# A change to a kernel

A Trainium2 kernel in raw Bass. Each change is traced through the code before it is run; then its result is given, and at the end why.

## The inputs

From the reference program:

~~~python
kernel_name = 'mk_flamingo_gated_d2_seqx_r8_1d5e99'
~~~

The reference program's inputs, by name, type and shape:

~~~text
x: float32 [64, 64, 128]
ctx_1024: float32 [64, 64, 128]
mask_BxS2_bk0: bool [64, 64]
g_xattn: float32 [2]
g_ffn: float32 [2]
L0_xattn_ln_x_g: float32 [128]
L0_xattn_ln_x_b: float32 [128]
L0_xattn_ln_l_g: float32 [128]
L0_xattn_ln_l_b: float32 [128]
L0_xattn_q_gamma: float32 [64]
L0_xattn_k_gamma: float32 [64]
L0_xattn_W_q: float32 [128, 128]
L0_xattn_W_kv: float32 [128, 256]
L0_xattn_W_out: float32 [128, 128]
L0_xattn_b_out: float32 [128]
L0_ffn_norm_g: float32 [128]
L0_ffn_norm_b: float32 [128]
L0_ffn_slot_g: float32 [128]
L0_ffn_slot_b: float32 [128]
L0_ffn_scale: float32 [1]
L0_ffn_slot_embeds: float32 [16, 64, 128]
L0_ffn_Wg: float32 [16, 128, 256]
L0_ffn_bg: float32 [16, 256]
L0_ffn_Wu: float32 [16, 128, 256]
L0_ffn_bu: float32 [16, 256]
L0_ffn_Wd: float32 [16, 256, 128]
L0_ffn_bd: float32 [16, 128]
L1_xattn_gamma_media: float32 [128]
L1_xattn_beta_media: float32 [128]
L1_xattn_gamma_lat: float32 [128]
L1_xattn_beta_lat: float32 [128]
L1_xattn_Wq: float32 [128, 1024]
L1_xattn_bq: float32 [1024]
L1_xattn_Wkv: float32 [128, 2048]
L1_xattn_bkv: float32 [2048]
L1_xattn_Wo: float32 [1024, 128]
L1_xattn_bo: float32 [128]
L1_ffn_router_w: float32 [8, 128]
L1_ffn_w_gate: float32 [8, 256, 128]
L1_ffn_w_up: float32 [8, 256, 128]
L1_ffn_w_down: float32 [8, 128, 256]
~~~

## The kernel

This version passes the check below. Parts that the changes do not touch are left out, as marked.

~~~python
from contextlib import ExitStack
import concourse.bass as bass
from concourse import mybir
F32 = mybir.dt.float32
F32R = mybir.dt.float32r
U8 = mybir.dt.uint8
U32 = mybir.dt.uint32
ALU = mybir.AluOpType
ACT = mybir.ActivationFunctionType
AX = mybir.AxisListType
P = 128
BATCHES = 64
SEQ = 64
D = 128
PAIRS = BATCHES // 2
OB = 8
OP = OB // 2
OT = OB * SEQ
OCTETS = BATCHES // OB
# ... lines 20 to 22 left out
def need(eng, sem, count):
    if isinstance(count, int) and count <= 0:
        return
    eng.wait_ge(sem, count)
# ... lines 27 to 34 left out
def has_core(o):
    return not (isinstance(o, int) and o < 0)
def has_head(o):
    return not (isinstance(o, int) and o >= OCTETS - 1)
def column(vector):
    return vector.rearrange("(d a) -> d a", a=1)
def all_rows(vector):
    return vector.partition_broadcast(P)
def over(ap, n, at):
    ap = ap.unsqueeze(at)
# ... lines 45 to 50 stand in the diff
        sb = self.sb(keep)
        self.x = sb("x", [P, PAIRS, D])
        self.bn = sb("x_bn", [P, PAIRS, 6])
        self.stats = sb("x_stats", [P, PAIRS, 2])
        self.inv = sb("x_inv", [P, PAIRS])
        self.cstats = sb("ctx_stats", [P, PAIRS, 2])
        self.cinv = sb("ctx_inv", [P, PAIRS])
        self.ident = sb("ident", [P, P])
        self.gates = sb("gates", [P, 4])
        self.stored = keep.enter_context(nc.semaphore("out_stored"))
    def sb(self, ctx):
        def make(name, shape, dt=F32):
            return ctx.enter_context(self.nc.sbuf_tensor(name, shape, dt))
        return make
    def bank(self, ctx, name, shape=None, banks=1):
        shape = shape or [P, 512 * banks]
        return ctx.enter_context(self.nc.psum_tensor(name, shape, F32))
# ... lines 68 to 77 left out
def product3(pe, out, stationary, moving, start=True, stop=True, **more):
    pe.matmul(out, stationary[0], moving[0], start=start, stop=False, **more)
    pe.matmul(out, stationary[0], moving[1], start=False, stop=False, **more)
    return pe.matmul(out, stationary[1], moving[0], start=False, stop=stop, **more)
def tokens(ap):
    return ap.rearrange("(p b) n d -> (b n) p d", b=2)
def stage_start(c):
    nc, ins = c.nc, c.ins
    with ExitStack() as ctx:
        sb, sem = c.sb(ctx), c.sem(ctx)
# ... lines 88 to 92 left out
        def _(sp):
# ... lines 94 to 96 left out
            for g in range(4):
                src = ins["g_ffn" if g % 2 else "g_xattn"][g // 2:g // 2 + 1]
                sp.dma_start(graw[:, g:g + 1], src.partition_broadcast(P)).then_inc(gate_loaded, 16)
        @block.gpsimd
        def _(pool):
            pool.memset(c.ident[:], 0.0).then_inc(zeroed, 1)
# ... lines 103 to 115 left out
def stage_attention0(c):
    nc, ins = c.nc, c.ins
    HEADS, DH = 2, 64
    with ExitStack() as ctx:
        sb, sem = c.sb(ctx), c.sem(ctx)
# ... lines 121 to 131 left out
        bias = sb("mask_bias", [P, BATCHES * SEQ], F32R)
        ones = sb("ones_row0", [P, P], F32R)
        xh, ch = sb("x_hat0", [P, OP, D]), sb("ctx_hat0", [P, OP, D])
# ... lines 135 to 148 left out
        fresh = sb("x_fresh0", [P, OP, D])
        bn = sb("bn_a", [P, OP, 6])
        X, K = c.bank(ctx, "psX", [P, OB, P], 2), c.bank(ctx, "psK", [P, OB // 2, 2 * D], 2)
        S, T = c.bank(ctx, "psS", [P, OB, P], 2), c.bank(ctx, "psT", [P, OB, P], 2)
# ... lines 153 to 156 left out
        s = {n: sem("a_" + n) for n in names.split()}
# ... lines 158 to 206 left out
        def _(dve):
# ... lines 208 to 221 left out
            def finish(o):
                need(dve, s["out_proj"], o + 1)
                need(dve, s["x_biased"], o + 1)
                xo = c.x[:, bass.ds(4 * o, OP), :]
                dve.scalar_tensor_tensor(fresh[:], T[:, 0:OP, :], c.gates[:, 0:1], xo, ALU.mult, ALU.add
                                         ).then_inc(s["x_new"], 1)
                keep_fresh(c, dve, o, fresh, bn, s["x_new"], s["bn"])
# ... lines 229 to 290 left out
        def _(act):
# ... lines 292 to 297 left out
            def body(o, par):
                h = o + 1
                if has_head(o):
# ... lines 301 to 303 left out
                    act.activation(kvin[:, :, SEQ:P], X[:, OP:OB, :].rearrange("p t (b n) -> p (t b) n", b=2),
                                   ACT.Identity, bias=cols[:, 3:4], scale=cols[:, 2:3]).then_inc(s["kv_in"], 1)
                    act.activation(lat[:], X[:, OP:OB, :], ACT.Identity, bias=cols[:, 3:4], scale=cols[:, 2:3]
                                   ).then_inc(s["kv_in"], 1)
                    act.activation(kvin[:, :, 0:SEQ], X[:, 0:OP, :].rearrange("p t (b n) -> p (t b) n", b=2),
                                   ACT.Identity, bias=cols[:, 1:2], scale=cols[:, 0:1]).then_inc(s["kv_in"], 1)
                if has_core(o):
                    for g in range(2):
                        r = half_of(g)
                        need(act, s["shifted"], 2 * o + g + 1)
                        act.activation(pr[:, r, :], pr[:, r, :], ACT.Exp).then_inc(s["exped"], 1)
                if has_head(o):
# ... lines 316 to 319 left out
                    act.copy(kv[1 - par][:, 0:OB // 2, :], K[:]).then_inc(s["kv_copied"], 1)
# ... lines 321 to 323 left out
                    act.copy(q[:], X[:, 0:OP, :]).then_inc(s["q_copied"], 1)
                if has_head(o):
                    need(act, s["kv_proj"], 2 * h + 2)
                    act.copy(kv[1 - par][:, OB // 2:OB, :], K[:]).then_inc(s["kv_copied"], 1)
                if has_core(o):
                    need(act, s["pt"], o + 1)
                    need(act, s["av"], o)
                    for g in range(2):
                        act.copy(pT[:, half_of(g), :], T[:, half_of(g), :]).then_inc(s["probsT"], 1)
# ... lines 333 to 337 left out
                if has_core(o):
# ... lines 339 to 341 left out
                    act.copy(oT[DH:P, :, :], S[DH:P, :, SEQ:P]).then_inc(s["oT_ready"], 1)
                if has_head(o):
                    need(act, s["kt"], h + 1)
                    need(act, s["sim"], 2 * (h - 1))
                    act.activation(kT[1 - par][:], X[:], ACT.Identity, scale=gam[:, 1:2]).then_inc(s["kT_ready"], 1)
# ... lines 347 to 356 left out
        def _(pe):
            pe.wait_ge(s["wq_loaded"], 48)
            def body(o, par):
                h = o + 1
                if has_head(o):
# ... lines 362 to 368 left out
                    last.then_inc(s["tx"], 1)
                if has_core(o):
                    need(pe, s["kT_ready"], o + 1)
                    need(pe, s["qT_ready"], o + 1)
                    if isinstance(o, int) and o == 0:
                        pe.wait_ge(s["ones_ready"], 3)
# ... lines 375 to 414 left out
                if has_head(o):
# ... lines 416 to 422 left out
                    for p in range(OP):
                        last = pe.transpose(K[:, p // 2, (p % 2) * D:(p % 2 + 1) * D], qn[:, p, :], c.ident[:])
                    last.then_inc(s["qt"], 1)
            walk(pe, body)
def stage_experts0(c):
    nc, ins = c.nc, c.ins
    E, F = 16, 2 * P
# ... lines 430 to 444 stand in the diff
        bcol = sb("b_cols", [P, 2, EH])
        ng, nb = sb("norm_g", [P, D]), sb("norm_b", [P, D])
# ... lines 447 to 461 stand in the diff
        eo = [sb(f"expert_out{i}", [P, OP, D]) for i in range(2)]
        fresh, bn = sb("x_fresh1", [P, OP, D]), sb("bn_b", [P, OP, 6])
        G = [c.bank(ctx, f"psG{i}") for i in range(2)]
        U = [c.bank(ctx, f"psU{i}") for i in range(2)]
        OUT, DN = c.bank(ctx, "psOut", [P, OP, D]), c.bank(ctx, "psDown", [P, OP, D])
# ... lines 467 to 477 stand in the diff
        work = gel[0][:, 0:2 * PAIRS].rearrange("p (a t) -> p a t", a=2)
        sbn = gel[1][:, 0:6 * CH].rearrange("p (t n) -> p t n", n=6)
        se_raw = hid[0][:].rearrange("p a (b d) -> p (a b) d", d=D)
        se_hat = hid[1][:].rearrange("p a (b d) -> p (a b) d", d=D)
# ... lines 482 to 487 stand in the diff
                         .rearrange("(c p) d -> p c d", p=P)).then_inc(s["slots_loaded"], 16)
            for n, name in enumerate(("slot_g", "slot_b")):
                sp.dma_start(slot_cols[:, n:n + 1], column(ins["L0_ffn_" + name])).then_inc(s["vecs_loaded"], 16)
            sp.dma_start(slot_cols[:, 2:3], all_rows(ins["L0_ffn_scale"])).then_inc(s["vecs_loaded"], 16)
            sp.dma_start(ng[:], all_rows(ins["L0_ffn_norm_g"])).then_inc(s["vecs_loaded"], 16)
            sp.dma_start(nb[:], all_rows(ins["L0_ffn_norm_b"])).then_inc(s["vecs_loaded"], 16)
            for n, name in enumerate(("bg", "bu")):
                sp.dma_start(b_rows[:, n, :], ins["L0_ffn_" + name].rearrange("e (h f) -> (e h) f", h=2)
                             ).then_inc(s["rows_loaded"], 16)
            sp.dma_start(wg_raw[:], ins["L0_ffn_Wg"].rearrange("e d f -> d e f")).then_inc(s["wg_loaded"], 16)
            sp.dma_start(wu_raw[:], ins["L0_ffn_Wu"].rearrange("e d f -> d e f")).then_inc(s["wu_loaded"], 16)
            sp.dma_start(wd[:], ins["L0_ffn_Wd"].rearrange("e (h f) o -> f e h o", h=2)).then_inc(s["wd_loaded"], 16)
            for e in range(2):
                sp.dma_start(bd[e * SEQ:(e + 1) * SEQ, :, :],
                             ins["L0_ffn_bd"].rearrange("(c e) d -> e c d", e=2)[e].partition_broadcast(SEQ)
# ... lines 503 to 514 stand in the diff
                        need(pool, s["tx"], o)
                        t = xn[1 - par]
# ... lines 517 to 524 stand in the diff
        @block.vector
        def _(dve):
            x_stats(c, dve, s["aggr"])
            dve.wait_ge(s["slots_loaded"], 16)
            for t in range(CH):
                dve.bn_stats(sbn[:, t, :], se_raw[:, t, :]).then_inc(s["slot_bn"], 1)
            for t in range(CH):
                dve.wait_ge(s["slot_bn"], t + 1)
                dve.bn_aggr(sst[:, t, :], sbn[:, t, :]).then_inc(s["slot_aggr"], 1)
            dve.wait_ge(s["slot_aggr"], CH)
            norm_scales(dve, work, [(c.stats, True), (sst, False)], s["inv_a"])
            dve.wait_ge(s["inv_b"], 2)
            dve.reciprocal(c.inv[:], work[:, 0, 0:PAIRS]).then_inc(s["inv_done"], 1)
            dve.reciprocal(sinv[:], work[:, 1, 0:CH]).then_inc(s["inv_done"], 1)
            dve.wait_ge(s["inv_done"], 2)
            for t in range(CH):
                dve.tensor_scalar(se_hat[:, t, :], se_raw[:, t, :], sst[:, t, 0:1], sinv[:, t:t + 1],
                                  ALU.subtract, ALU.mult).then_inc(s["slot_hat"], 1)
            dve.wait_ge(s["b_t"], 1)
            dve.tensor_copy(bcol[:], DN[:, 0, 0:2 * EH]).then_inc(s["b_ready"], 1)
# ... lines 545 to 553 stand in the diff
                q = 4 * k + 2 * e + half
                need(dve, s["up"], q + 1)
                need(dve, s["gelu"], q + 1)
                need(dve, s["down"], 2 * k)
                dve.scalar_tensor_tensor(hid[e][:, half, :], U[half][:], bcol[:, 1, 4 * ch + 2 * e + half:][:, 0:1],
                                         gel[half][:], ALU.add, ALU.mult).then_inc(s["hidden"], 1)
            def expert_out(k, g, ch):
                need(dve, s["down"], 2 * k + g + 1)
# ... lines 562 to 594 stand in the diff
                            t = 4 * (o + 1) + p
# ... lines 596 to 604 stand in the diff
                        need(dve, s["up"], 4 * k)
                        for b in range(2):
                            hi, lo = (sl[i][n][:].rearrange("p e (t b) n -> p e t b n", b=2)[:, :, :, b, :] for n in (0, 1))
# ... lines 608 to 643 stand in the diff
                act.wait_ge(s["inv_a"], n + 1)
                act.activation(work[:, n, 0:wide], work[:, n, 0:wide], ACT.Sqrt).then_inc(s["inv_b"], 1)
            act.wait_ge(s["slot_gb"], 1)
            act.wait_ge(s["slot_tx"], 1)
            act.activation(se_T, M[:].rearrange("p a n -> p (a n)"), ACT.Identity, bias=slot_gb[:, 1:2],
                           scale=slot_gb[:, 0:1]).then_inc(s["slot_T"], 1)
# ... lines 650 to 658 stand in the diff
                q = 4 * k + 2 * e + half
                need(act, s["gate"], q + 1)
# ... lines 661 to 685 stand in the diff
                        need(act, s["sl_lo"], k)
                        for b in range(2):
# ... lines 688 to 708 stand in the diff
            pe.wait_ge(s["rows_loaded"], 32)
            for n in range(2):
                last = pe.transpose(DN[:, 0, n * EH:(n + 1) * EH], b_rows[:, n, :], c.ident[0:EH, 0:EH])
            last.then_inc(s["b_t"], 1)
            pe.wait_ge(s["slot_hat"], CH)
            for t in range(CH):
                last = pe.transpose(M[:, t // OP, (t % OP) * P:(t % OP + 1) * P], se_hat[:, t, :], c.ident[:])
            last.then_inc(s["slot_tx"], 1)
            pe.wait_ge(s["slot_lo"], 1)
# ... lines 718 to 723 stand in the diff
                need(pe, s["sl_lo"], k + 1)
                x = [sl[ch % 2][n][:, e, :, :].rearrange("p b n -> p (b n)") for n in (0, 1)]
                cols = slice(half * P, (half + 1) * P)
                need(pe, s["gelu"], q - 1)
                product3(pe, G[half][:], [w[:, 2 * ch + e, cols] for w in wg], x).then_inc(s["gate"], 1)
                need(pe, s["hidden"], q - 1)
                product3(pe, U[half][:], [w[:, 2 * ch + e, cols] for w in wu], x).then_inc(s["up"], 1)
            def down(k, g, ch):
                need(pe, s["eo_ready"], 2 * k + g)
                for half in range(2):
                    need(pe, s["hidden"], 4 * k + 3 + half)
                    for j in range(OP):
                        b = OP * g + j
                        for e in range(2):
                            last = pe.matmul(DN[e * SEQ:(e + 1) * SEQ, j, :], hid[e][:, half, b * SEQ:(b + 1) * SEQ],
                                             wd[:, 2 * ch + e, half, :], start=(half == 0 and j == 0), stop=(half == 1),
                                             skip_group_check=True)
                last.then_inc(s["down"], 1)
            def combine(k, g, ch, o=None):
                need(pe, s["eo_ready"], 2 * k + g + 1)
                if g == 0:
                    need(pe, s["ct_ready"], k + 1)
                first = ch == 0 and g == 0
                if first:
# ... lines 748 to 780 stand in the diff
                        need(pe, s["sl_lo"], k + 1)
                        e = eb[i][:].rearrange("p (t b) n -> p t (b n)", b=2)
# ... lines 783 to 836 stand in the diff
    H = 8
    HP = H // 2
    SCALE = float(D) ** -0.5
    with ExitStack() as ctx:
        sb, sem = c.sb(ctx), c.sem(ctx)
# ... lines 842 to 845 left out
        a = [sb(f"A_{n}", [P, H, D], F32R) for n in ("hi", "lo")]
# ... lines 847 to 854 left out
        xh, ch = sb("x_hat2", [P, OP, D]), sb("ctx_hat2", [P, OP, D])
        kvT = [sb(f"kv_inT{i}", [P, OB, P]) for i in range(2)]
        kvN = [sb(f"kv_in2_{i}", [P, OB, D]) for i in range(2)]
        lat = [sb(f"latents_{n}", [P, OB, SEQ], F32R) for n in ("hi", "lo")]
# ... lines 859 to 863 left out
        fresh, bn = sb("x_fresh2", [P, D]), sb("bn_c", [P, 6])
        S = [c.bank(ctx, f"psS{i}", [P, HP, P]) for i in range(2)]
        X = c.bank(ctx, "psX2", [P, OB, P], 2)
        Q, T = c.bank(ctx, "psQ"), c.bank(ctx, "psT2", [P, HP, P])
        Y, O = c.bank(ctx, "psY"), c.bank(ctx, "psO2")
        WX = [(X[:, 0:HP, :], X[:, HP:H, :]), (S[0][:], S[1][:]), (T[:], Q[:].rearrange("p (h d) -> p h d", h=HP))]
# ... lines 870 to 876 left out
        def exists(o, j, back):
            return not isinstance(o, int) or 0 <= OB * o + j - back < BATCHES
# ... lines 879 to 890 left out
        def _(sp):
            sp.dma_start(b_rows[:, 0, :], ins["L1_xattn_bq"].rearrange("(h d) -> h d", h=H)).then_inc(s["rows_loaded"], 16)
            sp.dma_start(b_rows[:, 1, :], ins["L1_xattn_bkv"][H * D:2 * H * D].rearrange("(h d) -> h d", h=H)
                         ).then_inc(s["rows_loaded"], 16)
# ... lines 895 to 904 left out
        def _(pool):
            pool.wait_ge(s["b_ready"], 1)
            pool.tensor_copy(bv_all[:], over(b_cols[:, 1, :], P, 2)).then_inc(s["bv_ready"], 1)
            pool.wait_ge(s["bo_ready"], 1)
            pool.tensor_scalar(gbo[:], bo[:], c.gates[:, 2:3], None, ALU.mult).then_inc(s["gbo_ready"], 1)
            pool.wait_ge(s["gbo_ready"], 1)
            def slot(o, par, j):
                n = o * OB + j
                if exists(o, j, 1):
                    need(pool, s["row_inv"], n)
                    p = pr[(j - 1) % 4]
                    pool.tensor_tensor(p[:], p[:], over(rs[:], P, 2), ALU.mult).then_inc(s["normed"], 1)
                if j == 0 and has_head(o):
                    need(pool, s["x_hat"], o + 2)
                    xo = c.x[:, bass.ds(4 * (o + 1), OP), :]
                    pool.tensor_tensor(xo, xo, over(gbo[:], OP, 1), ALU.add).then_inc(s["x_biased"], 1)
# ... lines 921 to 928 left out
        def _(dve):
# ... lines 930 to 932 left out
            dve.reciprocal(c.inv[:], work[:, 0, :]).then_inc(s["inv_done"], 1)
            dve.wait_ge(s["inv_done"], 1)
            def hats(h):
# ... lines 936 to 940 left out
                last.then_inc(s["x_hat"], 1)
# ... lines 942 to 956 left out
            dve.tensor_copy(a_raw[:], X[:]).then_inc(s["a_raw"], 1)
            dve.wait_ge(s["cq_prod"], 1)
            dve.tensor_scalar(cq[:], Y[:, 0:H], SCALE, None, ALU.mult).then_inc(s["cq_ready"], 1)
            dve.wait_ge(s["a_hi"], 1)
            dve.tensor_tensor(a[1][:], a_raw[:], a[0][:].bitcast(F32), ALU.subtract).then_inc(s["a_lo"], 1)
            dve.wait_ge(s["b_prod"], 1)
            dve.tensor_copy(bh[:], X[:]).then_inc(s["bh_ready"], 1)
# ... lines 964 to 974 left out
                    dve.tensor_tensor(pr[j % 4][:], S[j % 2][:], over(nmax[j % 2][:], P, 2), ALU.add).then_inc(s["shifted"], 1)
# ... lines 976 to 995 left out
        def _(act):
# ... lines 997 to 1002 left out
            def q_out(o, par, h):
# ... lines 1004 to 1006 left out
                act.activation(qT[1 - par][:, :, h, :], Q[:].rearrange("p (b n) -> p b n", b=OB), ACT.Identity,
                               bias=cq[:, h:h + 1], scale=SCALE).then_inc(s["q_ready"], 1)
# ... lines 1009 to 1043 left out
        def _(pe):
# ... lines 1045 to 1049 left out
            for w in range(3):
                for h in range(H):
                    src = wq[:, h, :] if w == 0 else wkv[:, (w - 1) * H + h, :]
# ... lines 1053 to 1132 left out
def stage_experts1(c):
    nc, ins = c.nc, c.ins
    E, HALVES = 8, 2
    WB = E * HALVES // OP
    TAKEN = -3e38
    with ExitStack() as ctx:
        sb, sem = c.sb(ctx), c.sem(ctx)
        raw = [sb(f"w_{n}_raw1", [P, E * HALVES, P]) for n in ("gate", "up", "down")]
        wgu = [[sb(f"w_{n}T_{m}1", [P, E * HALVES, P], F32R) for m in ("hi", "lo")] for n in ("gate", "up")]
        wd = sb("w_downT1", [P, E * HALVES, D])
        r_raw = sb("router_raw", [E, D])
        rw = [sb(f"routerT_{m}", [P, E], F32R) for m in ("hi", "lo")]
        work = sb("inv_work3", [P, 1, PAIRS])
        xh = [sb(f"x_hat3_{i}", [P, OP, D]) for i in range(2)]
        lnT = [sb(f"x_normedT3_{m}", [P, OCTETS, OT], F32R) for m in ("hi", "lo")]
# ... lines 1148 to 1151 left out
        top, first = sb("top", [P, 2, PAIRS]), sb("first", [P, PAIRS])
# ... lines 1153 to 1156 left out
        G = [c.bank(ctx, f"psG3_{i}") for i in range(2)]
        U = [c.bank(ctx, f"psU3_{i}") for i in range(2)]
# ... lines 1159 to 1161 left out
        WX = [G[0], U[0], G[1], U[1]]
# ... lines 1163 to 1191 left out
        def _(dve):
# ... lines 1193 to 1199 left out
            def x_hat(o):
# ... lines 1201 to 1258 left out
            def add(o, e):
# ... lines 1260 to 1282 left out
        def _(act):
# ... lines 1284 to 1296 left out
            for k in range(3 * WB):
                act.wait_ge(s["wt"], k + 1)
                r = slice(k % WB * OP, (k % WB + 1) * OP)
                src = WX[k % 4][:].rearrange("p (a b) -> p a b", b=P)
# ... lines 1301 to 1317 left out
        def _(pe):
# ... lines 1319 to 1360 left out
            def down(o, e):
                q = E * o + e
                need(pe, s["hidden"], 2 * (q + 1))
                if isinstance(o, int) and q < 2:
                    pe.wait_ge(s["copied"], 1)
                need(pe, s["added"], q - 1)
                for t in range(OP):
                    for half in range(HALVES):
                        last = pe.matmul(Y[e % 2][:, t, :], hid[e % 2][:, half, t * P:(t + 1) * P],
                                         wd[:, HALVES * e + half, :], start=(half == 0), stop=(half == 1))
                last.then_inc(s["down"], 1)
# ... lines 1372 to 1388 left out
def keep_fresh(c, dve, o, fresh, bn, made, bn_done):
    need(dve, made, o + 1)
    for p in range(OP):
        dve.bn_stats(bn[:, p, :], fresh[:, p, :]).then_inc(bn_done, 1)
    dve.tensor_scalar(c.x[:, bass.ds(4 * o, OP), :], fresh[:], 1.0, None, ALU.mult)
    need(dve, bn_done, 4 * o + 4)
    dve.tensor_scalar(c.bn[:, bass.ds(4 * o, OP), :], bn[:], 1.0, None, ALU.mult)
# ... lines 1396 to 1408 left out
def kernel(**inputs):
# ... lines 1410 to 1414 left out
    for name, value in inputs.items():
        a = np.ascontiguousarray(value)
        arrays[f"in_{name}"] = a
        ins[name] = nc.dram_tensor(f"in_{name}", a.shape, mybir.dt.from_np(a.dtype), kind="ExternalInput").ap()
# ... lines 1419 to 1422 left out
~~~

## The check

Each version is built for the chip and then run in the instruction-level simulator with its race detector on. The run must end, and the outputs must be finite and agree with the reference within bounds. A version can fail by a data race, a semaphore race, a deadlock, NaN or inf, wrong values, a read of memory that it has not written, or a refusal by the build. The simulator fills memory that was never written with NaN and refuses most reads of bytes that still belong to an earlier tile.

## Change 1, to the kernel above

~~~diff
--- before.py
+++ after.py
@@ -45,6 +45,8 @@
     shape = list(ap.shape)
     shape[at] = n
     return ap.to_broadcast(shape)
+def lined_up(nc):
+    return (nc.sbuf_base + 31) // 32 * 32
 class Chip:
     def __init__(self, nc, ins, out, keep):
         self.nc, self.ins, self.out, self.keep = nc, ins, out, keep
@@ -430,15 +432,17 @@
     CH = E // 2
     EH = 2 * E
     LAST = CH * OCTETS - 1
+    EARLY = ((), (), (), (), (2,), (), (5,), (7,))
+    LATE = ((), (), (0,), (1,), (3,), (4,), (6,), ())
     with ExitStack() as ctx:
         sb, sem = c.sb(ctx), c.sem(ctx)
-        def pair(n):
-            at = (nc.sbuf_base + 31) // 32 * 32
-            return sb(n + "_raw", [P, E, F]), nc.alloc_sbuf_tensor_at(n + "_lo", [P, E, F], F32R, offset=at)
-        wg_raw, a_ = pair("w_gate")
-        wu_raw, b_ = pair("w_up")
-        wg = [sb("w_gate_hi", [P, E, F], F32R)[:], a_[:]]
-        wu = [sb("w_up_hi", [P, E, F], F32R)[:], b_[:]]
+        wg_hi, wu_hi = sb("w_gate_hi", [P, E, F], F32R), sb("w_up_hi", [P, E, F], F32R)
+        wg_at = lined_up(nc)
+        wg_raw = sb("w_gate_raw", [P, E, F])
+        wu_at = lined_up(nc)
+        wu_raw = sb("w_up_raw", [P, E, F])
+        wg = [wg_hi, nc.alloc_sbuf_tensor_at("w_gate_lo", [P, E, F], F32R, offset=wg_at)]
+        wu = [wu_hi, nc.alloc_sbuf_tensor_at("w_up_lo", [P, E, F], F32R, offset=wu_at)]
         wd = sb("w_down", [P, E, 2, D])
         seT = [sb(f"slotsT_{n}", [P, E * SEQ], F32R) for n in ("hi", "lo")]
         bd = sb("b_down", [P, CH, D])
@@ -447,15 +451,20 @@
         slot_cols = sb("slot_cols", [P, 3])
         slot_gb = sb("slot_gb", [P, 2])
         sst, sinv = sb("slot_stats", [P, CH, 2]), sb("slot_inv", [P, CH])
+        ones = sb("ones_col", [P, 1])
         xh = sb("x_hat1", [P, OP, D])
         xn = [sb(f"x_normed1_{i}", [P, OP, D]) for i in range(2)]
-        lnT = [[sb(f"x_normedT_{n}{i}", [P, OT], F32R) for n in ("hi", "lo")] for i in range(2)]
-        ca = [sb(f"combine{i}", [P, OP, E * SEQ]) for i in range(2)]
-        na, ra = sb("neg_max_c", [P, OP]), [sb(f"combine_inv{i}", [P, OP]) for i in range(2)]
+        lnT = [sb(f"x_normedT_{n}", [P, OT], F32R) for n in ("hi", "lo")]
+        raw = sb("logits0", [P, CH, OT])
+        nm = sb("neg_max_d", [P, CH, OB])
+        top = sb("top_over_chunks", [P, OT])
+        mtok, mb = sb("max_c", [P, OP]), sb("max_c_row", [P, OT])
         eb = [sb(f"dispatchT{i}", [P, OB, SEQ]) for i in range(2)]
-        nm, rb = sb("neg_max_d", [P, OB]), sb("dispatch_inv", [P, OB])
+        rb = sb("dispatch_inv", [P, OB])
         dn = sb("dispatch", [P, OP, P])
-        ct = [sb(f"combineT{i}", [P, OP, P]) for i in range(2)]
+        ct = [sb(f"combineT{i}", [P, OP, P]) for i in range(4)]
+        total = sb("combine_sum", [P, OP, P])
+        ra = sb("combine_inv", [P, OP])
         sl = [[sb(f"slots_{n}{i}", [P, 2, OB, SEQ], F32R) for n in ("hi", "lo")] for i in range(2)]
         gel = [sb(f"gelu{i}", [P, OT]) for i in range(2)]
         hid = [sb(f"hidden{i}", [P, 2, OT]) for i in range(2)]
@@ -467,11 +476,12 @@
         M = c.bank(ctx, "psM", [P, 2, 512], 2)
         M0 = M[:, 0, :]
         M1 = M[:, 1, :].rearrange("p (t s) -> p t s", t=OP)
-        names = ("wg_loaded wu_loaded wd_loaded slots_loaded vecs_loaded rows_loaded split_hi split_lo "
+        G0 = G[0][:].rearrange("p (t s) -> p t s", t=OP)
+        names = ("wg_loaded wu_loaded wd_loaded slots_loaded vecs_loaded rows_loaded split_hi split_lo ones_ready "
                  "aggr inv_a inv_b inv_done slot_bn slot_aggr slot_gb slot_hat slot_tx slot_T slot_hi slot_lo b_t b_ready "
-                 "x_hat x_scaled x_normed tx lnT_hi lnT_lo la la_max la_exp la_inv la_gated lb lb_max lb_shifted lb_exp "
-                 "lb_sum lb_inv eb_normed td d_ready ct_t ct_ready sl sl_hi sl_lo gate up gelu hidden down eo_ready "
-                 "combined x_new bn")
+                 "x_hat x_scaled x_normed tx lnT_hi lnT_lo lb lb_max raw top_t mtok mb mb_ready "
+                 "shifted eb_exp eb_sum eb_inv eb_normed td d_ready sl sl_hi sl_lo ct_sub ct_ready ct_summed "
+                 "den den_inv den_gated gate up gelu hidden down eo_ready combined x_new bn")
         s = {n: sem("b_" + n) for n in names.split()}
         block = ctx.enter_context(nc.Block())
         b_rows = eo[0][0:EH, 0:2, :]
@@ -482,6 +492,8 @@
         se_T = hid[0][:].rearrange("p a n -> p (a n)")
         def exists(o, ch, ahead):
             return not isinstance(o, int) or 0 <= CH * o + ch + ahead <= LAST
+        def score_bank(o, n):
+            return M0 if has_core(o) else (M0, M[:, 1, :], G[0][:], G[1][:])[n % 4]
         @block.sync
         def _(sp):
             sp.dma_start(se_raw, ins["L0_ffn_slot_embeds"].rearrange("e s d -> (e s) d")
@@ -503,12 +515,35 @@
                              ).then_inc(s["wd_loaded"], 16)
         @block.gpsimd
         def _(pool):
+            pool.memset(ones[:], 1.0).then_inc(s["ones_ready"], 1)
             pool.wait_ge(s["vecs_loaded"], 16 * 5)
             pool.tensor_scalar(slot_gb[:], slot_cols[:, 0:2], slot_cols[:, 2:3], None, ALU.mult
                                ).then_inc(s["slot_gb"], 1)
+            def shift_combine(o, ch):
+                k = o * CH + ch
+                need(pool, s["mb_ready"], o + 1)
+                need(pool, s["raw"], k + 1)
+                need(pool, s["combined"], 2 * (k - 3))
+                need(pool, s["ct_summed"], 7 * o + ch - 4)
+                pool.tensor_tensor(ct[ch % 4][:].rearrange("p t n -> p (t n)"), raw[:, ch, :], mb[:], ALU.subtract
+                                   ).then_inc(s["ct_sub"], 1)
+            def sum_combine(o, ch):
+                k = o * CH + ch
+                need(pool, s["ct_ready"], k + 1)
+                if ch == 1:
+                    need(pool, s["den"], o)
+                else:
+                    need(pool, s["ct_summed"], 7 * o + ch - 1)
+                pool.tensor_tensor(total[:], ct[0][:] if ch == 1 else total[:], ct[ch % 4][:], ALU.add
+                                   ).then_inc(s["ct_summed"], 1)
             def body(o, par):
                 for ch in range(CH):
                     k = o * CH + ch
+                    if has_core(o):
+                        if ch == 0:
+                            shift_combine(o, 0)
+                        if ch < CH - 1:
+                            shift_combine(o, ch + 1)
                     if ch == 0 and has_head(o):
                         need(pool, s["x_hat"], o + 2)
                         need(pool, s["sl"], 8 * o)
@@ -517,8 +552,11 @@
                         pool.tensor_tensor(t[:], xh[:], over(ng[:], OP, 1), ALU.mult).then_inc(s["x_scaled"], 1)
                         need(pool, s["x_scaled"], o + 2)
                         pool.tensor_tensor(t[:], t[:], over(nb[:], OP, 1), ALU.add).then_inc(s["x_normed"], 1)
+                    if has_core(o):
+                        if ch < CH - 1:
+                            sum_combine(o, ch + 1)
                     if exists(o, ch, 2):
-                        need(pool, s["lb_inv"], k + 3)
+                        need(pool, s["eb_inv"], k + 3)
                         e = eb[ch % 2]
                         pool.tensor_tensor(e[:], e[:], over(rb[:], SEQ, 2), ALU.mult).then_inc(s["eb_normed"], 1)
             walk(pool, body)
@@ -545,9 +583,9 @@
             dve.wait_ge(s["slot_hi"], 1)
             dve.tensor_tensor(seT[1][:], se_T, seT[0][:].bitcast(F32), ALU.subtract).then_inc(s["slot_lo"], 1)
             dve.wait_ge(s["split_hi"], 1)
-            dve.tensor_tensor(wg[1], wg_raw[:], wg[0].bitcast(F32), ALU.subtract).then_inc(s["split_lo"], 1)
+            dve.tensor_tensor(wg[1][:], wg_raw[:], wg[0][:].bitcast(F32), ALU.subtract).then_inc(s["split_lo"], 1)
             dve.wait_ge(s["split_hi"], 2)
-            dve.tensor_tensor(wu[1], wu_raw[:], wu[0].bitcast(F32), ALU.subtract).then_inc(s["split_lo"], 1)
+            dve.tensor_tensor(wu[1][:], wu_raw[:], wu[0][:].bitcast(F32), ALU.subtract).then_inc(s["split_lo"], 1)
             dve.wait_ge(s["split_lo"], 2)
             dve.wait_ge(s["wd_loaded"], 48)
             def hidden(k, e, ch, half):
@@ -562,33 +600,31 @@
                 need(dve, s["combined"], 2 * k + g - 1)
                 dve.tensor_tensor(eo[g][:], DN[:], over(bd[:, ch, :], OP, 1), ALU.add
                                   ).then_inc(s["eo_ready"], 1)
-            def finish(o, par):
+            def column_max(o, n):
+                j = 8 * (o + 1) + n
+                need(dve, s["lb"], j + 1)
+                if n == 1:
+                    need(dve, s["top_t"], o + 1)
+                    need(dve, s["raw"], j)
+                if n > 0:
+                    need(dve, s["lb_max"], j)
+                    dve.tensor_tensor(top[:], raw[:, 0, :] if n == 1 else top[:], score_bank(o, n), ALU.max)
+                dve.tensor_reduce(nm[:, n, :], score_bank(o, n).rearrange("p (b n) -> p b n", b=OB), AX.X, ALU.max,
+                                  negate=True).then_inc(s["lb_max"], 1)
+            def finish(o):
                 need(dve, s["combined"], 2 * CH * (o + 1))
                 need(dve, s["x_normed"], o + 1)
+                need(dve, s["den_gated"], o + 1)
                 for p in range(OP):
-                    last = dve.scalar_tensor_tensor(fresh[:, p, :], OUT[:, p, :], ra[par][:, p:p + 1],
+                    last = dve.scalar_tensor_tensor(fresh[:, p, :], OUT[:, p, :], ra[:, p:p + 1],
                                                     c.x[:, 4 * o + p, :], ALU.mult, ALU.add)
                 last.then_inc(s["x_new"], 1)
-                keep_fresh(c, dve, o, fresh, bn, s["x_new"], s["bn"])
             def body(o, par):
                 for ch in range(CH):
                     k = o * CH + ch
-                    if has_core(o):
-                        hidden(k, 0, ch, 0)
-                        if exists(o, ch, -1):
-                            expert_out(k - 1, 1, (ch - 1) % CH)
-                    if exists(o, ch, 2):
-                        e = eb[ch % 2]
-                        need(dve, s["lb"], k + 3)
-                        scores = M0.rearrange("p (b n) -> p b n", b=OB)
-                        dve.tensor_reduce(nm[:], scores, AX.X, ALU.max, negate=True).then_inc(s["lb_max"], 1)
-                        need(dve, s["lb_max"], k + 3)
-                        need(dve, s["td"], k + 1)
-                        dve.tensor_tensor(e[:], scores, over(nm[:], SEQ, 2), ALU.add).then_inc(s["lb_shifted"], 1)
-                    if has_core(o):
-                        hidden(k, 0, ch, 1)
-                        if ch == 0 and not (isinstance(o, int) and o == 0):
-                            finish(o - 1, 1 - par)
+                    done = ch == 0 and not (isinstance(o, int) and o <= 0)
+                    if has_core(o) and exists(o, ch, -1):
+                        expert_out(k - 1, 1, (ch - 1) % CH)
                     if ch == 0 and has_head(o):
                         need(dve, s["x_normed"], o + 1)
                         for p in range(OP):
@@ -596,9 +632,50 @@
                             last = dve.tensor_scalar(xh[:, p, :], c.x[:, t, :], c.stats[:, t, 0:1],
                                                      c.inv[:, bass.ds(t, 1)], ALU.subtract, ALU.mult)
                         last.then_inc(s["x_hat"], 1)
+                    if has_head(o):
+                        for n in EARLY[ch]:
+                            column_max(o, n)
+                    if has_core(o):
+                        hidden(k, 0, ch, 0)
+                        hidden(k, 0, ch, 1)
+                    if exists(o, ch, 2):
+                        n = (ch + 2) % CH
+                        need(dve, s["raw"], k + 3)
+                        need(dve, s["lb_max"], k + 3)
+                        need(dve, s["td"], k + 1)
+                        dve.tensor_tensor(eb[ch % 2][:], raw[:, n, :].rearrange("p (b n) -> p b n", b=OB),
+                                          over(nm[:, n, :], SEQ, 2), ALU.add).then_inc(s["shifted"], 1)
                     if has_core(o):
                         hidden(k, 1, ch, 0)
                         hidden(k, 1, ch, 1)
+                    if has_head(o):
+                        for n in LATE[ch]:
+                            column_max(o, n)
+                        if ch == 1:
+                            need(dve, s["lnT_hi"], o + 2)
+                            need(dve, s["lb"], 8 * (o + 1))
+                            dve.tensor_tensor(lnT[1][:], G[0][:], lnT[0][:].bitcast(F32), ALU.subtract
+                                              ).then_inc(s["lnT_lo"], 1)
+                        if ch == CH - 1:
+                            need(dve, s["top_t"], o + 2)
+                            need(dve, s["mb"], o + 1)
+                            dve.tensor_reduce(mtok[:], G0, AX.X, ALU.max).then_inc(s["mtok"], 1)
+                    if done:
+                        finish(o - 1)
+                    if has_core(o):
+                        expert_out(k, 0, ch)
+                    if has_core(o) and ch == CH - 1:
+                        need(dve, s["den"], o + 1)
+                        need(dve, s["x_new"], o)
+                        dve.reciprocal(ra[:], U[0][:, 0:OP]).then_inc(s["den_inv"], 1)
+                        need(dve, s["den_inv"], o + 1)
+                        dve.tensor_scalar(ra[:], ra[:], c.gates[:, 1:2], None, ALU.mult).then_inc(s["den_gated"], 1)
+                    if exists(o, ch, 2):
+                        need(dve, s["eb_exp"], k + 3)
+                        need(dve, s["eb_normed"], k + 2)
+                        dve.tensor_reduce(rb[:], eb[ch % 2][:], AX.X, ALU.add).then_inc(s["eb_sum"], 1)
+                        need(dve, s["eb_sum"], k + 3)
+                        dve.reciprocal(rb[:], rb[:]).then_inc(s["eb_inv"], 1)
                     if exists(o, ch, 1):
                         i = (ch + 1) % 2
                         need(dve, s["sl_hi"], k + 2)
@@ -608,36 +685,12 @@
                             last = dve.tensor_tensor(
                                 lo, M[:, b, :].rearrange("p (t e n) -> p e t n", t=OP, e=2), hi.bitcast(F32), ALU.subtract)
                         last.then_inc(s["sl_lo"], 1)
-                    if has_core(o):
-                        expert_out(k, 0, ch)
-                    if ch == 1 and has_head(o):
-                        need(dve, s["lnT_hi"], o + 2)
-                        need(dve, s["la"], 4 * o)
-                        need(dve, s["lb"], 8 * o)
-                        t = lnT[1 - par]
-                        dve.tensor_tensor(t[1][:], M0, t[0][:].bitcast(F32), ALU.subtract).then_inc(s["lnT_lo"], 1)
-                    if 2 <= ch < 2 + OP and has_head(o):
-                        p = ch - 2
-                        need(dve, s["la"], 4 * (o + 1) + p + 1)
-                        need(dve, s["la_exp"], 4 * (o + 1) + p)
-                        dve.tensor_reduce(na[:, p:p + 1], M[:].rearrange("p a n -> p (a n)"), AX.X, ALU.max, negate=True
-                                          ).then_inc(s["la_max"], 1)
-                        if p == OP - 1:
-                            need(dve, s["la_exp"], 4 * (o + 2))
-                            r = ra[1 - par]
-                            dve.reciprocal(r[:], r[:]).then_inc(s["la_inv"], 1)
-                            need(dve, s["la_inv"], o + 2)
-                            dve.tensor_scalar(r[:], r[:], c.gates[:, 1:2], None, ALU.mult).then_inc(s["la_gated"], 1)
-                    if exists(o, ch, 2):
-                        e = eb[ch % 2]
-                        need(dve, s["lb_exp"], k + 3)
-                        need(dve, s["eb_normed"], k + 2)
-                        dve.tensor_reduce(rb[:], e[:], AX.X, ALU.add).then_inc(s["lb_sum"], 1)
-                        need(dve, s["lb_sum"], k + 3)
-                        dve.reciprocal(rb[:], rb[:]).then_inc(s["lb_inv"], 1)
+                    if done:
+                        keep_fresh(c, dve, o - 1, fresh, bn, s["x_new"], s["bn"])
             walk(dve, body)
             expert_out(LAST, 1, CH - 1)
-            finish(OCTETS - 1, 1)
+            finish(OCTETS - 1)
+            keep_fresh(c, dve, OCTETS - 1, fresh, bn, s["x_new"], s["bn"])
         @block.scalar
         def _(act):
             for n, wide in enumerate((PAIRS, CH)):
@@ -650,9 +703,9 @@
             act.wait_ge(s["slot_T"], 1)
             act.copy(seT[0][:], se_T).then_inc(s["slot_hi"], 1)
             act.wait_ge(s["wg_loaded"], 16)
-            act.copy(wg[0], wg_raw[:]).then_inc(s["split_hi"], 1)
+            act.copy(wg[0][:], wg_raw[:]).then_inc(s["split_hi"], 1)
             act.wait_ge(s["wu_loaded"], 16)
-            act.copy(wu[0], wu_raw[:]).then_inc(s["split_hi"], 1)
+            act.copy(wu[0][:], wu_raw[:]).then_inc(s["split_hi"], 1)
             act.wait_ge(s["b_ready"], 1)
             act.wait_ge(s["split_lo"], 2)
             def gelu(k, e, ch, half):
@@ -661,25 +714,46 @@
                 need(act, s["hidden"], q - 1)
                 act.activation(gel[half][:], G[half][:], ACT.Gelu, bias=bcol[:, 0, 4 * ch + 2 * e + half:][:, 0:1]
                                ).then_inc(s["gelu"], 1)
+            def keep_raw(o, n):
+                j = 8 * (o + 1) + n
+                need(act, s["lb"], j + 1)
+                need(act, s["shifted"], j - 7)
+                need(act, s["ct_sub"], j - 7)
+                act.copy(raw[:, n, :], score_bank(o, n)).then_inc(s["raw"], 1)
+            def exp_combine(o, ch):
+                k = o * CH + ch
+                need(act, s["ct_sub"], k + 1)
+                act.activation(ct[ch % 4][:], ct[ch % 4][:], ACT.Exp).then_inc(s["ct_ready"], 1)
             def body(o, par):
                 for ch in range(CH):
                     k = o * CH + ch
                     i = (ch + 1) % 2
+                    if has_head(o):
+                        for n in EARLY[ch]:
+                            keep_raw(o, n)
                     if has_core(o):
-                        gelu(k, 0, ch, 0)
-                        gelu(k, 0, ch, 1)
+                        for e in range(2):
+                            for half in range(2):
+                                gelu(k, e, ch, half)
+                    if has_head(o):
+                        for n in LATE[ch]:
+                            keep_raw(o, n)
                     if exists(o, ch, 1):
                         need(act, s["td"], k + 2)
                         need(act, s["sl"], k + 1)
                         act.copy(dn[:], M1).then_inc(s["d_ready"], 1)
+                    if ch == 1 and has_head(o):
+                        need(act, s["tx"], o + 2)
+                        need(act, s["lb"], 8 * (o + 1))
+                        act.copy(lnT[0][:], G[0][:]).then_inc(s["lnT_hi"], 1)
+                    if exists(o, ch, 2):
+                        need(act, s["shifted"], k + 3)
+                        act.activation(eb[ch % 2][:], eb[ch % 2][:], ACT.Exp).then_inc(s["eb_exp"], 1)
                     if has_core(o):
-                        gelu(k, 1, ch, 0)
-                    if exists(o, ch, 1):
-                        need(act, s["ct_t"], k + 2)
-                        need(act, s["combined"], 2 * k)
-                        act.copy(ct[i][:], M1).then_inc(s["ct_ready"], 1)
-                    if has_core(o):
-                        gelu(k, 1, ch, 1)
+                        if ch == 0:
+                            exp_combine(o, 0)
+                        if ch < CH - 1:
+                            exp_combine(o, ch + 1)
                     if exists(o, ch, 1):
                         need(act, s["sl"], k + 2)
                         need(act, s["up"], 4 * k)
@@ -688,21 +762,10 @@
                             hi = sl[i][0][:].rearrange("p e (t b) n -> p e t b n", b=2)[:, :, :, b, :]
                             last = act.copy(hi, M[:, b, :].rearrange("p (t e n) -> p e t n", t=OP, e=2))
                         last.then_inc(s["sl_hi"], 1)
-                    if ch == 1 and has_head(o):
-                        need(act, s["tx"], o + 2)
-                        need(act, s["la"], 4 * o)
-                        need(act, s["lb"], 8 * o)
-                        act.copy(lnT[1 - par][0][:], M0).then_inc(s["lnT_hi"], 1)
-                    if exists(o, ch, 2):
-                        need(act, s["lb_shifted"], k + 3)
-                        act.activation(eb[ch % 2][:], eb[ch % 2][:], ACT.Exp).then_inc(s["lb_exp"], 1)
-                    if 2 <= ch < 2 + OP and has_head(o):
-                        p = ch - 2
-                        need(act, s["la_max"], 4 * (o + 1) + p + 1)
-                        need(act, s["ct_t"], 8 * o)
-                        need(act, s["x_new"], o)
-                        act.activation(ca[1 - par][:, p, :], M[:].rearrange("p a n -> p (a n)"), ACT.Exp,
-                                       bias=na[:, p:p + 1], accum_out=ra[1 - par][:, p:p + 1]).then_inc(s["la_exp"], 1)
+                    if ch == CH - 1 and has_head(o):
+                        need(act, s["mb"], o + 2)
+                        need(act, s["ct_sub"], 8 * (o + 1))
+                        act.copy(mb[:], G[1][:]).then_inc(s["mb_ready"], 1)
             walk(act, body)
         @block.tensor
         def _(pe):
@@ -718,6 +781,16 @@
             pe.wait_ge(s["b_ready"], 1)
             pe.wait_ge(s["split_lo"], 2)
             pe.wait_ge(s["wd_loaded"], 48)
+            pe.wait_ge(s["ones_ready"], 1)
+            def scores(o, n):
+                j = 8 * (o + 1) + n
+                need(pe, s["lnT_hi"], o + 2)
+                need(pe, s["lnT_lo"], o + 2)
+                back = 1 if has_core(o) else 4
+                need(pe, s["raw"], j + 1 - back)
+                need(pe, s["lb_max"], j + 1 - back)
+                product3(pe, score_bank(o, n), [w[:, n * P:(n + 1) * P] for w in seT], [w[:] for w in lnT]
+                         ).then_inc(s["lb"], 1)
             def gate_up(k, e, ch, half):
                 q = 4 * k + 2 * e + half
                 need(pe, s["sl_hi"], k + 1)
@@ -748,33 +821,34 @@
                     need(pe, s["x_new"], o)
                 for j in range(OP):
                     t, r = 2 * g + j // 2, slice(j % 2 * SEQ, (j % 2 + 1) * SEQ)
-                    last = pe.matmul(OUT[r, t, :], ct[ch % 2][:, t, r], eo[g][:, j, :], start=first and j < 2,
+                    last = pe.matmul(OUT[r, t, :], ct[ch % 4][:, t, r], eo[g][:, j, :], start=first and j < 2,
                                      stop=(ch == CH - 1), skip_group_check=True)
                 last.then_inc(s["combined"], 1)
             def body(o, par):
                 for ch in range(CH):
                     k = o * CH + ch
                     i = (ch + 1) % 2
+                    if has_head(o):
+                        for n in EARLY[ch]:
+                            need(pe, s["sl_hi"], k + 1)
+                            need(pe, s["sl_lo"], k + 1)
+                            scores(o, n)
                     if has_core(o):
-                        gate_up(k, 0, ch, 0)
-                        if exists(o, ch, -1):
-                            down(k - 1, 1, (ch - 1) % CH)
-                            combine(k - 1, 0, (ch - 1) % CH, o)
-                    if exists(o, ch, 2):
-                        need(pe, s["sl_hi"], k + 1)
-                        need(pe, s["sl_lo"], k + 1)
+                        if ch == 0:
+                            need(pe, s["mtok"], o + 1)
+                            need(pe, s["mb_ready"], o + 1)
+                            need(pe, s["den_inv"], o)
                         if ch == 2 and has_head(o):
                             need(pe, s["lnT_hi"], o + 2)
                             need(pe, s["lnT_lo"], o + 2)
-                        if 3 <= ch <= 6 and has_head(o):
-                            need(pe, s["la_exp"], 4 * (o + 1) + ch - 2)
-                        need(pe, s["lb_shifted"], k + 2)
-                        c2 = (ch + 2) % CH
-                        ln = lnT[par if ch < CH - 2 else 1 - par]
-                        product3(pe, M0, [w[:, c2 * P:(c2 + 1) * P] for w in seT], [w[:] for w in ln]
-                                 ).then_inc(s["lb"], 1)
-                    if has_core(o):
-                        gate_up(k, 0, ch, 1)
+                        for e in range(2):
+                            for half in range(2):
+                                gate_up(k, e, ch, half)
+                    if has_head(o):
+                        for n in LATE[ch]:
+                            scores(o, n)
+                    if has_core(o) and exists(o, ch, -1):
+                        combine(k - 1, 1, (ch - 1) % CH)
                     if exists(o, ch, 1):
                         need(pe, s["eb_normed"], k + 2)
                         need(pe, s["sl_hi"], k + 1)
@@ -783,54 +857,49 @@
                         for t in range(OP):
                             last = pe.transpose(M1[:, t, :], e[:, t, :], c.ident[:])
                         last.then_inc(s["td"], 1)
+                    if ch == 1 and has_head(o):
+                        need(pe, s["x_normed"], o + 2)
+                        need(pe, s["gelu"], 4 * k + 3)
+                        for t in range(OP):
+                            last = pe.transpose(G0[:, t, :], xn[1 - par][:, t, :], c.ident[:])
+                        last.then_inc(s["tx"], 1)
+                    if ch == CH - 1 and has_head(o):
+                        need(pe, s["lb_max"], 8 * (o + 2))
+                        need(pe, s["gelu"], 4 * k + 3)
+                        for t in range(OP):
+                            last = pe.transpose(G0[:, t, :], top[:, t * P:(t + 1) * P], c.ident[:])
+                        last.then_inc(s["top_t"], 1)
+                    if ch == CH - 1 and has_core(o):
+                        need(pe, s["ct_summed"], 7 * (o + 1))
+                        need(pe, s["hidden"], 4 * k + 3)
+                        for t in range(OP):
+                            last = pe.matmul(U[0][:, t:t + 1], total[:, t, :], ones[:], start=True, stop=True)
+                        last.then_inc(s["den"], 1)
                     if has_core(o):
-                        if exists(o, ch, -1):
-                            combine(k - 1, 1, (ch - 1) % CH)
-                        gate_up(k, 1, ch, 0)
+                        down(k, 0, ch)
                     if exists(o, ch, 1):
                         need(pe, s["d_ready"], k + 2)
-                        src = ca[par if ch < CH - 1 else 1 - par]
-                        c1 = (ch + 1) % CH
-                        if c1 == 0:
-                            need(pe, s["la_exp"], 4 * (o + 2))
-                        for t in range(OP):
-                            last = pe.transpose(M1[:, t, :], src[:, t, c1 * P:(c1 + 1) * P], c.ident[:])
-                        last.then_inc(s["ct_t"], 1)
-                    if has_core(o):
-                        gate_up(k, 1, ch, 1)
-                    if exists(o, ch, 1):
-                        need(pe, s["ct_ready"], k + 2)
-                        if exists(o, ch, 2):
-                            need(pe, s["lb_shifted"], k + 3)
+                        if has_head(o):
+                            n = 8 * (o + 1) + max(sum(EARLY[:ch + 1] + LATE[:ch + 1], ()), default=-1) + 1
+                            need(pe, s["raw"], n)
+                            need(pe, s["lb_max"], n)
                         src = xn[par if ch < CH - 1 else 1 - par]
                         for b in range(OB):
                             r = slice((b % 2) * SEQ, (b % 2 + 1) * SEQ)
                             last = pe.matmul(M[:, b % 2, (b // 2) * P:(b // 2 + 1) * P], src[r, b // 2, :],
                                              dn[r, b // 2, :], start=True, stop=True)
                         last.then_inc(s["sl"], 1)
+                    if ch == CH - 1 and has_head(o):
+                        need(pe, s["mtok"], o + 2)
+                        need(pe, s["gelu"], 4 * k + 4)
+                        for t in range(OP):
+                            last = pe.matmul(G[1][:, t * P:(t + 1) * P], mtok[:, t:t + 1].to_broadcast([P, P]), c.ident[:],
+                                             start=True, stop=True)
+                        last.then_inc(s["mb"], 1)
                     if has_core(o):
-                        down(k, 0, ch)
-                    if ch == 1 and has_head(o):
-                        need(pe, s["x_normed"], o + 2)
-                        need(pe, s["sl_hi"], k + 2)
-                        need(pe, s["sl_lo"], k + 2)
-                        for t in range(OP):
-                            last = pe.transpose(M[:, 0, t * P:(t + 1) * P], xn[1 - par][:, t, :], c.ident[:])
-                        last.then_inc(s["tx"], 1)
-                    if 2 <= ch < 2 + OP and has_head(o):
-                        p = ch - 2
-                        need(pe, s["sl_hi"], k + 2)
-                        need(pe, s["sl_lo"], k + 2)
-                        need(pe, s["lnT_hi"], o + 2)
-                        need(pe, s["lnT_lo"], o + 2)
-                        need(pe, s["la_exp"], 4 * (o + 1) + p)
-                        for half in range(2):
-                            last = product3(pe, M[:, half, :], [w[:, p * P:(p + 1) * P] for w in lnT[1 - par]],
-                                            [w[:, half * 512:(half + 1) * 512] for w in seT])
-                        last.then_inc(s["la"], 1)
+                        down(k, 1, ch)
+                        combine(k, 0, ch, o)
             walk(pe, body)
-            down(LAST, 1, CH - 1)
-            combine(LAST, 0, CH - 1)
             combine(LAST, 1, CH - 1)
 def stage_attention1(c):
     nc, ins = c.nc, c.ins
~~~

### Trace

1. The hunks in order:
- `lined_up` rounds `nc.sbuf_base` up to 32.
- `EARLY`/`LATE` schedule score chunks. Weight pairs are reallocated as handles, with the low halves over the raw bytes.
- `ones` is added, `lnT` becomes one pair, `raw`, `top`, `mtok`, `mb` and `total` are added, `ct` has four buffers, `ra` one, and `ca` goes.
- The semaphore names change, and `G0` and `score_bank` appear.
- Pool gains `shift_combine` and `sum_combine`.
- DVE gains `column_max`, `mtok` and `den_inv`; `finish` is split from `keep_fresh`.
- ACT gains `keep_raw`, `exp_combine` and the `mb` copy.
- PE gains `scores`, the `top` transposes, the `den` and `mb` matmuls; its tail shrinks.

2. Space and names. `ca` frees 32 KiB and `lnT` 4 KiB. `raw` takes 16 KiB, `top`, `mb` and `total` 2 KiB each, and two more `ct` 4 KiB. The total falls. There are 61 stage semaphores against the 256 on the core, of which some are reserved. `wg_at` is taken directly before `wg_raw`, likewise for `wu`. All uses now index handles with `[:]` or slices. The subtraction remains elementwise over identical bytes, and `split_hi` orders it.

3. Score order. The lists give ch2:0, ch3:1, ch4:2,3, ch5:4, ch6:5,6, ch7:7. All three engines visit early before late, so `lb` counts match `j = 8*(o+1)+n`. In the prologue, score 4 reuses M0 after raw and lb_max reach 1 (`back = 4`). Score 6 reuses G[0] after 3, and score 7 reuses G[1] after 4. With a core, `back = 1`: chunk 3 at ch4 waits for both readers of chunk 2.

4. Can a score overwrite slots data in M0? Early scores wait for `sl_hi` and `sl_lo` at `k+1`; late ones follow `gate_up`, which needs both. In the prologue the first `sl` is at ch7. Before `sl`, PE waits for raw and lb_max at `8*(o+1)+max+1`: for o=-1, ch7 that is 8; for o=0, ch4 it is 12. The slots matmuls are ordered after the score readers.

5. In the prologue, does `td` overwrite M1 while `keep_raw(5)` reads it? `td` waits for `eb_normed` 1, which follows `eb_inv`, `eb_sum` and `eb_exp` 1. ACT issues that exp at ch6 after raw copies 5 and 6. The Trainium skill's PSUM page calls the ScalarE and VectorE queues strict FIFO, and the increment is on an engine instruction. DVE's `column_max(6)` has also waited for lb_max 6. The same chain protects G[0] from the `top` transposes, since PE does `td` first. `mb` writes G[1] after raw reaches 8.

6. Are `raw`, `nm` and `top` reused safely? `keep_raw` needs `shifted` and `ct_sub` at j-7: for octet 1 chunk 0 that is 1, for chunk 7 it is 8. Both producers reach these by ch5 and ch6 of octet 0. At ch6 the next octet's chunk 0 is shifted with raw and lb_max 8o+9, which is right. `column_max` for n=1 waits for raw 0 and the previous `top_t`; later updates wait for `lb_max` j, which follows the prior write of `top`.

7. Is the wait in `shift_combine` one short? At o=0, ch=4 it overwrites ct[0] and requires `ct_summed` 0, though the sum reading ct[0] makes it 1. `shift_combine(4)` is issued in Pool body ch3. Before it, `sum_combine(3)` in body ch2 waited for 2. The first sum is therefore complete. PE's reader is covered by `combined` 2*(4-3)=2. At the octet edge, Pool has observed 7(o-1)+6 before chunk 0. No gap remains.

8. The combine values. `top` is the maximum over eight chunks, PE transposes it to tokens, and `mtok` reduces over slots. Multiplying a broadcast `mtok` column by identity gives out[i,j] = mtok[j], so `mb` holds each token's maximum on every partition. Exponentials are summed into `total`: seven adds cover eight chunks. `total.T @ ones` gives each token's denominator as a column. Each `start=True` clears bits, not neighbouring columns' data, and nothing accumulates later. Values agree with softmax over all slots.

9. Is a cycle introduced in a middle octet, k=16, ch0? PE has `mtok` 3, `mb_ready` 3 and `den_inv` 2 from octet 1. It runs the gates, combine(15,1), td for 17, down(16,0), sl, down(16,1), then combine(16,0). DVE begins with expert_out(15,1), enabled by down 32 issued in the previous trip. It runs the hidden products, then `finish(1)` on combined 32, then expert_out(16,0). The final combine waits for x_new 2, already reachable. No cycle.

10. The remaining joints. At ch1, `tx` waits for x_normed, and gelu 4k+3 frees G[0]. `lnT` writers wait for lb 8(o+1), and ch2 gates wait for both copies. At ch7, column 7 precedes `top_t`, `mtok` precedes `mb`, and Pool finished its seventh sum in body ch6, so `den` can proceed. It writes U[0] after hidden 4k+3; the next octet waits for `den_inv`. ACT's `mb` copy waits for ct_sub 8(o+1). At the end, down(63,1) and combine(63,0) are in the body, combine(63,1) follows, and the DVE tail has matching counts of 128 and 8.

11. Does a bank conflict exist between readers? `keep_raw` on ACT and `column_max` on DVE both start on `lb` j+1 and read one score bank in all quadrants; for the same chunk no line orders them. The PSUM page says concurrent ScalarE and VectorE reads collide too on the chip. Bytes are only read, so an address-conflict detector has no write to report, but a bank-conflict check could. The printed code does not settle whether the check counts two reads. The slots copies, by contrast, are ordered by `sl_hi`.

12. Weighing: the counts, reuses, values and last octet close. The riskiest reuse is prologue M1, closed by `need(pe, s["eb_normed"], k + 2)`. The open exposure is the paired reading of score banks. The forecast is a pass, with B as the principal alternative.

Verdict before the run: it passes the check (chance of passing: 66 in 100).

### Result

The version failed with a data race.

~~~text
PsumBankConflict: PSUM bank conflict (core 0): Activation READ(psM) and the earlier DVE READ(psM) both use PSUM bank 6, partitions 0-31, and nothing orders them: the earlier instruction is DVE instruction #466 and engine Activation is only synchronized with DVE instructions through #465.
Prior Instruction I-2097 : DVE TensorReduce wait:S[b_lb]>=1 out=[dt.float32@neg_max_d_set:[[64, 128], [1, 8]]] in=[dt.float32@psM_set:[[1024, 128], [64, 8], [1, 64]]] op=AluOpType.max axis=AxisListType.X negate=True  update:S[b_lb_max]++1
Current Instruction I-4069 : ACT TensorCopy wait:S[b_lb]>=1 out=[dt.float32@logits0_set:[[4096, 128], [1, 512]]] in=[dt.float32@psM_set:[[1024, 128], [1, 512]]]  update:S[b_raw]++1
~~~

## Trying a fix

Step 11 found this fault: Activation I-4069 is `keep_raw` and DVE I-2097 is `column_max`, both waiting only for `b_lb` 1 and reading bank 6 of psM. ACT is synchronized through DVE #465, not the reduction #466. One wait for `lb_max` j+1 in `keep_raw` supplies the order for all four banks.

~~~diff
--- before.py
+++ after.py
@@ -718,4 +718,5 @@
                 j = 8 * (o + 1) + n
                 need(act, s["lb"], j + 1)
+                need(act, s["lb_max"], j + 1)
                 need(act, s["shifted"], j - 7)
                 need(act, s["ct_sub"], j - 7)
~~~

For each chunk, `lb_max` j+1 follows both DVE reads of the score bank, so ACT now reads after them. The new risk is a cycle. `column_max` for chunk 1 waits for raw of chunk 0 only, and DVE's earlier hidden products need gelus that ACT issues before the late copies. Early columns depend on the previous trip. No count or space changes. A second fault in this large rewrite, hidden so far, is the main remaining risk. Chance of passing: 80 in 100.

The patched version passed the check.

The run confirms that ordering the two readers removes the reported conflict and that the new wait closes no cycle; the patched version was not run on a chip. It cures the fault and gives up the overlap of the two reads. The forecast's "both DVE reads" fails for chunk 0, where `if n > 0:` leaves one read. Another place to mend is `column_max`: it could wait for `raw` at `j + 1` and read `raw[:, n, :]`.

## Why change 1 failed

The deciding rule is that two engines reading one PSUM bank and quadrant conflict, even read against read. It comes from the message, and the Trainium skill's PSUM page states it too. Before the change ACT and DVE never read a score bank unordered: ACT took the dispatch exponentials from SBUF after `lb_shifted`, and it read the combine scores in `M` only after `la_max`, which the DVE maximum raises.

The conflict matters on a chip too. The page reports `PSUM_COLLISION` for ScalarE-read with VectorE-read when the streams overlap, with colliding readers mostly getting wrong data.

The trace in hindsight. Step 11 found the exact pair and gave the PSUM page's rule, then left it open: "The printed code does not settle whether the check counts two reads." Step 12 weighed it as mere exposure. The run shows that the detector reports a bank conflict between two reads. The code alone showed both engines starting on `lb` at `j + 1` with no edge between them, at the very first score chunk.

Steps 3 and 4 checked PE's overwrites against the two readers, not the readers against each other.

Step 7 holds for the case it traces. The `ct_summed` wait is one short at ch = 4, but `sum_combine(3)` has already waited for `7 * o + 2`. At the octet edge the count is short for ch 0 to 3 as well. Earlier Pool waits cover those: 7(o-1)+6 before chunks 0 to 2, and `7 * o + 1` in `sum_combine(2)` before chunk 3. The patched version keeps that count and passes.

To carry over. When a change lets ScalarE and VectorE both consume one PSUM bank after the same PE increment, look for a wait, direct or through other instructions, that orders the two consumers. Two reads in one bank and quadrant conflict just as a read and a write do.
